# A change to a kernel

A Trainium2 kernel in Tile. Each change is traced through the code before it is run; then its result is given, and at the end why.

## The kernel

This version passes the check below. Parts that the changes do not touch are left out, as marked.

~~~python
import math
from contextlib import ExitStack
import concourse.bass as bass
import concourse.tile as tile
from concourse import mybir
from concourse.ap import dram_disjoint_views
from concourse.masks import make_identity
from concourse._compat import with_exitstack
F32 = mybir.dt.float32
I32 = mybir.dt.int32
AF = mybir.ActivationFunctionType
ALU = mybir.AluOpType
AX = mybir.AxisListType
ROUND = 12582912.0
TWO_PI = 6.283185
EPS = 1e-5
@with_exitstack
def kernel_body(
    ctx: ExitStack,
    tc: tile.TileContext,
    x: bass.AP,
    proj: bass.AP,
    Wq: bass.AP,
    bq: bass.AP,
    Wk: bass.AP,
    bk: bass.AP,
    Wv: bass.AP,
    bv: bass.AP,
    Wo: bass.AP,
    bo: bass.AP,
    W1: bass.AP,
    b1: bass.AP,
    W2: bass.AP,
    b2: bass.AP,
    Wr: bass.AP,
    br: bass.AP,
    out: bass.AP,
):
    nc = tc.nc
    B, L, D = x.shape
    P = 128
    DH, M = proj.shape
    H = D // DH
    NC = L // P
    E, _, FF = W1.shape
    NF = FF // P
    NJ = 32 // DH
    NG = P // 32
    NS = NC + NJ
    class InOrder:
        def __init__(self, engine):
            self.engine = engine
        def __getattr__(self, op):
            def call(*args, **kwargs):
                ins = getattr(self.engine, op)(*args, **kwargs)
                tc.keep_in_program_order(ins)
                return ins
            return call
    pe, act, dve, pool = (InOrder(e) for e in (nc.tensor, nc.scalar, nc.vector, nc.gpsimd))
    const = ctx.enter_context(tc.tile_pool(name="const", bufs=1))
    io = ctx.enter_context(tc.tile_pool(name="io", bufs=2))
    seq = ctx.enter_context(tc.tile_pool(name="seq", bufs=1))
    small = ctx.enter_context(tc.tile_pool(name="small", bufs=2))
    feat = ctx.enter_context(tc.tile_pool(name="feat", bufs=2))
    wpool = ctx.enter_context(tc.tile_pool(name="wpool", bufs=4))
    keep = ctx.enter_context(tc.tile_pool(name="keep", bufs=5))
    slots = ctx.enter_context(tc.tile_pool(name="slots", bufs=3))
    groups = ctx.enter_context(tc.tile_pool(name="groups", bufs=2))
    ps_p = ctx.enter_context(tc.tile_pool(name="ps_p", bufs=1, space=bass.MemoryType.PSUM))
    ps_a = ctx.enter_context(tc.tile_pool(name="ps_a", bufs=1, space=bass.MemoryType.PSUM))
    ps_f = ctx.enter_context(tc.tile_pool(name="ps_f", bufs=3, space=bass.MemoryType.PSUM))
    def mm(*args, **kwargs):
        pe.matmul(*args, **kwargs)
    def tr(*args):
        pe.transpose(*args)
    def abank(name):
        return ps_a.tile([P, 512], F32, tag="a", name=name)
    def fbank(name):
        return ps_f.tile([P, 512], F32, tag="f", name=name)
    def act_copy(dst, src):
        act.activation(dst, src, AF.Identity)
    xs = {}
    def load_x(b):
        t = io.tile([P, NC, D], F32, tag="x", name=f"x_{b}", bufs=3)
        nc.sync.dma_start(out=t, in_=x[b].rearrange("(p c) d -> p c d", c=NC))
        xs[b] = t
    load_x(0)
    wnat = const.tile([P, 4, D], F32, name="wnat")
    for i, w in enumerate((Wq, Wk, Wv, Wo)):
        nc.scalar.dma_start(out=wnat[:, i, :], in_=w)
    ident = const.tile([P, P], F32, name="ident")
    make_identity(nc, ident)
    def column(value, name):
        t = const.tile([P, 1], F32, name=name)
        nc.gpsimd.memset(t, value)
        return t
    magic = column(ROUND, "magic")
    halfpi = column(math.pi / 2, "halfpi")
    eps = column(EPS, "eps")
    mhalf = column(-0.5, "mhalf")
    onehalf = column(1.5, "onehalf")
    mone = column(-1.0, "mone")
    one = column(1.0, "one")
    euler = column(math.e, "euler")
    low = column(-3e38, "low")
    def small_wide(t):
        return t.to_broadcast([P, NC])
    mask = const.tile([P, NJ], F32, name="mask")
    nc.vector.tensor_reduce(
        mask, ident.rearrange("p (g j d) -> p j g d", j=NJ, d=DH), AX.XY, ALU.add
    )
    prep = const.tile([P, M], F32, name="prep")
    for h in range(H):
        nc.sync.dma_start(out=prep[DH * h : DH * (h + 1), :], in_=proj)
    pbd = const.tile([P, NJ * M], F32, name="pbd")
    nc.vector.tensor_tensor(
# ... lines 117 to 121 left out
    cmask = const.tile([P, NJ, D], F32, name="cmask")
# ... lines 123 to 127 left out
    NB = E * NF
    brow = const.tile([NB + 2, P], F32, name="brow")
# ... lines 130 to 132 left out
    b1s = const.tile([E, FF], F32, name="b1s")
    nc.scalar.dma_start(out=b1s, in_=b1)
    bvb = const.tile([P, D], F32, name="bvb")
    nc.gpsimd.dma_start(out=bvb, in_=bv.partition_broadcast(P))
    bob = const.tile([P, D], F32, name="bob")
    nc.gpsimd.dma_start(out=bob, in_=bo.partition_broadcast(P))
    brb = const.tile([P, E], F32, name="brb")
    nc.gpsimd.dma_start(out=brb, in_=br.partition_broadcast(P))
    wr = const.tile([P, E], F32, name="wr")
    nc.gpsimd.dma_start(out=wr, in_=Wr)
    b2s = const.tile([E, D], F32, name="b2s")
    nc.gpsimd.dma_start(out=b2s, in_=b2)
    desc = const.tile([P, NC, E], F32, name="desc")
# ... lines 146 to 156 left out
    gstart = [sum(GROUPS[:i]) for i in range(len(GROUPS))]
    NT = [NC * 2 * n + E - 1 for n in GROUPS]
    zero = const.tile([P, 4 * D], F32, name="zero")
    nc.gpsimd.memset(zero, 0.0)
    ys_d, os_d = [], []
# ... lines 162 to 164 left out
    def clear(i):
        for t0 in range(0, NT[i], 4):
            k = min(4, NT[i] - t0)
            nc.sync.dma_start(
                out=ys_d[i][t0 * P : (t0 + k) * P, :].rearrange("(p k) d -> p (k d)", k=k),
                in_=zero[:, 0 : k * D],
            )
    ones = const.tile([P, P], F32, name="ones")
    nc.gpsimd.memset(ones, 1.0)
    ltri = const.tile([P, P], F32, name="ltri")
# ... lines 175 to 177 left out
    upto = const.tile([P, E, E], F32, name="upto")
# ... lines 179 to 181 left out
    ramp_i = const.tile([P, max(NT)], I32, name="ramp_i")
    nc.gpsimd.iota(ramp_i, pattern=[[1, max(NT)]], base=0, channel_multiplier=0)
    ramp = const.tile([P, max(NT)], F32, name="ramp")
    nc.gpsimd.tensor_copy(ramp, ramp_i)
    own_i = const.tile([P, 1], I32, name="own_i")
    nc.gpsimd.iota(own_i, pattern=[[0, 1]], base=0, channel_multiplier=1)
    own = const.tile([P, 1], F32, name="own")
# ... lines 189 to 192 left out
    wT = const.tile([P, 4, D], F32, name="wT")
# ... lines 194 to 196 left out
    bcol = const.tile([P, NB + 2], F32, name="bcol")
    dve.tensor_copy(bcol, bps[:, 0 : NB + 2])
    scale = 1.0 / (2.0 * math.pi * math.sqrt(DH))
    bqk = const.tile([P, 2], F32, name="bqk")
    dve.tensor_scalar(bqk, bcol[:, NB : NB + 2], scale, None, ALU.mult)
    bdiag = const.tile([P, NF, E * E], F32, name="bdiag")
# ... lines 203 to 206 left out
    nb1s = const.tile([E, FF], F32, name="nb1s")
    nc.vector.tensor_scalar(nb1s, b1s, -1.0, None, ALU.mult)
    tasks = {}
    now = 0
    def at(step, slot, fn):
        assert (step, SLOTS.index(slot)) >= (now, 0), (step, slot)
        tasks.setdefault((step, slot), []).append(fn)
    def run(slot):
        for fn in tasks.pop((now, slot), ()):
            fn()
    def stage(index, name):
        t = wpool.tile([P, FF + NF * D], F32, tag="w", name=name)
        nc.sync.dma_start(out=t, in_=wcat[index].rearrange("o p n -> (o p) n"))
        return t
    shift = const.tile([E, D], F32, name="shift")
    def shifts():
        sps = fbank("sps")
        for e in range(E):
            wst = stage(slice(e, e + 1), f"wsh_{e}")
            for c in range(NF):
                mm(
                    sps[0:E, 0:D],
                    bdiag[:, c, ts(e, E)],
                    wst[:, FF + D * c : FF + D * (c + 1)],
                    start=(e == 0 and c == 0),
                    stop=(e == E - 1 and c == NF - 1),
                )
            yield
        dve.tensor_tensor(shift, sps[0:E, 0:D], b2s, ALU.add)
        yield
    def front_act(p, name):
        r = feat.tile([P, NG * 512], F32, tag="r", name="r" + name)
        act.activation(r, p.rearrange("p g n -> p (g n)"), AF.Identity, bias=magic, scale=1.0)
        return r
    def front_dve(p, r):
        dve.scalar_tensor_tensor(
            r, r, ROUND, p.rearrange("p g n -> p (g n)"), ALU.subtract, ALU.subtract
        )
    def absolute(r, name):
        f = feat.tile([P, 2, NG * 512], F32, tag="f", name="f" + name)
        dve.tensor_scalar(
            f[:, 1, :].bitcast(I32), r.bitcast(I32), 0x7FFFFFFF, None, ALU.bitwise_and
        )
        return f
    def stats(z, mv, chunks):
        st = small.tile([P, NC, 6], F32, tag="st", name="st", bufs=4)
        for c in chunks:
            dve.bn_stats(st[:, c, :], z[:, c, :])
            dve.bn_aggr(mv[:, c, :], st[:, c, :])
    def inverse(mv, eng):
        ve = small.tile([P, NC], F32, tag="ve", name="ve")
        pool.tensor_tensor(ve, mv[:, :, 1], small_wide(eps), ALU.add)
        rs = small.tile([P, NC], F32, tag="rs", name="rs")
        pool.tensor_tensor(rs, ve, small_wide(mhalf), ALU.pow)
        nw = small.tile([P, NC], F32, tag="nw", name="nw")
        eng.tensor_tensor(nw, rs, rs, ALU.mult)
        eng.tensor_tensor(nw, nw, ve, ALU.mult)
        eng.tensor_scalar(nw, nw, mhalf, onehalf, ALU.mult, ALU.add)
        eng.tensor_tensor(rs, rs, nw, ALU.mult)
        nb = small.tile([P, NC], F32, tag="nb", name="nb")
        eng.tensor_tensor(nb, mv[:, :, 0], rs, ALU.mult)
        eng.tensor_tensor(nb, nb, small_wide(mone), ALU.mult)
        return rs, nb
    def normalize(dst, z, rs, nb, eng):
        for c in range(NC):
            eng.tensor_scalar(
                dst[:, c, :], z[:, c, :], rs[:, c : c + 1], nb[:, c : c + 1], ALU.mult, ALU.add
            )
    class Sequence:
        def __init__(self, b):
            self.b = b
            self.g = group_of(b)
        def p_xT(self):
            b = self.b
            self.xt = xs.pop(b)
            if 0 < b < B - 2:
                load_x(b + 2)
            self.ps = fbank(f"xT_ps_{b}")
            for c in range(NC):
                tr(self.ps[:, ts(c)], self.xt[:, c, :], ident)
        def v_xT(self):
            self.xT = seq.tile([P, L], F32, tag="xT", name=f"xT_{self.b}")
            act_copy(self.xT, self.ps)
            self.xb = seq.tile([P, NC, D], F32, tag="xb", name=f"xb_{self.b}", bufs=2)
            pool.tensor_tensor(
                self.xb, self.xt, bob.unsqueeze(1).to_broadcast([P, NC, D]), ALU.add
            )
        def p_qk(self, i):
            self.ps = fbank(f"{'qk'[i]}ps_{self.b}")
            mm(self.ps, wT[:, i, :], self.xT, start=True, stop=True)
        def v_qk(self, i):
            t = seq.tile(
                [P, L], F32, tag="qk"[i] + "T", name=f"{'qk'[i]}T_{self.b}", bufs=2 - i
            )
            if i:
                dve.tensor_scalar(
                    t, self.ps, bcol[:, NB + i : NB + i + 1], scale, ALU.add, ALU.mult
                )
                self.kT = t
            else:
                act.activation(t, self.ps, AF.Identity, bias=bqk[:, 0:1], scale=scale)
                self.qT = t
        def p_v(self):
            self.ps = fbank(f"vps_{self.b}")
            for c in range(NC):
                mm(self.ps[:, ts(c)], self.xT[:, ts(c)], wT[:, 2, :], start=True, stop=True)
        def v_v(self):
            v = seq.tile([P, NC, D], F32, tag="v", name=f"v_{self.b}")
            dve.tensor_tensor(
                v,
                self.ps.rearrange("p (c d) -> p c d", d=D),
                bvb.unsqueeze(1).to_broadcast([P, NC, D]),
                ALU.add,
            )
            self.vm = seq.tile([P, NC, NJ, D], F32, tag="vm", name=f"vm_{self.b}")
# ... lines 322 to 328 left out
        def prepare(self, s0):
            at(s0, "b2", self.p_xT)
            at(s0, "e3", self.v_xT)
            at(s0 + 1, "b2", lambda: self.p_qk(0))
            at(s0 + 1, "e3", lambda: self.v_qk(0))
            at(s0 + 2, "b2", lambda: self.p_qk(1))
            at(s0 + 2, "e3", lambda: self.v_qk(1))
            at(s0 + 2, "b3", self.p_v)
            at(s0 + 3, "e1", self.v_v)
        def prepare_now(self):
            self.p_xT()
            self.v_xT()
            for i in range(2):
                self.p_qk(i)
                self.v_qk(i)
            self.p_v()
            self.v_v()
        def phases(self, i):
            p = ps_p.tile([P, NG, 512], F32, tag="p", name=f"p{'kq'[i >= NC]}_{self.b}_{i}")
            for g in range(NG):
                r0 = 32 * g
                if i < NC:
                    lhs, rhs = self.kT[r0 : r0 + 32, ts(i)], pbd[r0 : r0 + 32, :]
                else:
                    lhs, rhs = pbd[r0 : r0 + 32, ts(i - NC)], self.qT[r0 : r0 + 32, :]
                mm(p[:, g, :], lhs, rhs, start=True, stop=True)
            return p
# ... lines 356 to 383 left out
        def v_kvT(self):
            self.kvs = seq.tile([P, 2 * M], F32, tag="kvs", name=f"kvs_{self.b}")
            dve.tensor_scalar(self.kvs, self.kvT[:, 0 : 2 * M], 1.0 / M, None, ALU.mult)
        def p_kv(self):
            self.kps = fbank(f"kvps_{self.b}")
            for cs in range(2):
                tr(self.kps[:, ts(cs)], self.kvs[:, ts(cs)], ident)
        def v_kv(self):
            self.kv = seq.tile([P, 2, NJ, D], F32, tag="kv", name=f"kv_{self.b}")
            dve.tensor_tensor(
                self.kv,
                self.kps[:, 0 : 2 * M]
                .rearrange("p (s d) -> p s d", s=2)
                .unsqueeze(2)
                .to_broadcast([P, 2, NJ, D]),
                cmask.unsqueeze(1).to_broadcast([P, 2, NJ, D]),
                ALU.mult,
            )
        def v_aT(self):
            self.aT = seq.tile([P, L], F32, tag="aT", name=f"aT_{self.b}")
            act_copy(self.aT, self.oT)
        def p_z(self):
            self.zps = fbank(f"zps_{self.b}")
            for c in range(NC):
                mm(self.zps[:, ts(c)], self.aT[:, ts(c)], wT[:, 3, :], start=True, stop=True)
        def v_z(self):
            self.z = seq.tile([P, NC, D], F32, tag="z", name=f"z_{self.b}")
            dve.tensor_tensor(
                self.z, self.zps.rearrange("p (c d) -> p c d", d=D), self.xb, ALU.add
            )
            self.mv = small.tile([P, NC, 2], F32, tag="mv", name=f"mv_{self.b}")
            stats(self.z, self.mv, range(NC))
        def v_y(self):
            rs, nb = inverse(self.mv, self.side)
            self.y = keep.tile([P, NC, D], F32, tag="y", name=f"y_{self.b}", bufs=3)
            normalize(self.y, self.z, rs, nb, self.side)
        def p_yT(self):
            self.yps = fbank(f"yT_ps_{self.b}")
            for c in range(NC):
                tr(self.yps[:, ts(c)], self.y[:, c, :], ident)
        def v_yT(self):
            self.yT = seq.tile([P, L], F32, tag="yT", name=f"yT_{self.b}")
            act_copy(self.yT, self.yps)
        def p_route(self):
            self.lps = fbank(f"lps_{self.b}")
            for c in range(NC):
                mm(
                    self.lps[:, E * c : E * (c + 1)], self.yT[:, ts(c)], wr,
                    start=True, stop=True,
                )
        def v_route(self):
            shape = [P, NC, E]
            lg = small.tile(shape, F32, tag="lg", name=f"lg_{self.b}")
            dve.tensor_tensor(
                lg,
                self.lps[:, 0 : NC * E].rearrange("p (c e) -> p c e", e=E),
                brb.unsqueeze(1).to_broadcast(shape),
                ALU.add,
            )
            self.lg = lg
            self.m1, oh1 = self.first_max(lg, 1)
            self.oh = (oh1,)
        def first_max(self, src, n):
            shape = [P, NC, E]
            def wide(a):
                return a.unsqueeze(2).to_broadcast(shape)
            m = small.tile([P, NC], F32, tag=f"m{n}", name=f"m{n}_{self.b}")
            dve.tensor_reduce(m, src, AX.X, ALU.max)
            q = small.tile(shape, F32, tag=f"q{n}", name=f"q{n}_{self.b}")
            dve.tensor_tensor(q, src, wide(m), ALU.is_equal)
            dve.tensor_tensor(q, q, desc, ALU.mult)
            qm = small.tile([P, NC], F32, tag=f"qm{n}", name=f"qm{n}_{self.b}")
            dve.tensor_reduce(qm, q, AX.X, ALU.max)
            oh = keep.tile(shape, F32, tag=f"oh{n}", name=f"oh{n}_{self.b}")
            dve.tensor_tensor(oh, q, wide(qm), ALU.is_equal)
            return m, oh
        def v_second(self):
            b, eng = self.b, self.side
            shape = [P, NC, E]
            def wide(a):
                return a.unsqueeze(2).to_broadcast(shape)
            def stile(tag):
                return small.tile(shape, F32, tag=tag, name=f"{tag}_{b}")
            def col(tag):
                return small.tile([P, NC], F32, tag=tag, name=f"{tag}_{b}")
            (oh1,), m1 = self.oh, self.m1
            l2 = stile("l2")
            dve.scalar_tensor_tensor(l2, oh1, -3e38, self.lg, ALU.mult, ALU.add)
            m2, oh2 = self.first_max(l2, 2)
            self.oh = (oh1, oh2)
            self.chosen = small.tile(shape, F32, tag="chosen", name=f"chosen_{b}")
            eng.tensor_tensor(self.chosen, oh1, oh2, ALU.add)
            self.before = small.tile([P, NC + 1, E], F32, tag="before", name=f"before_{b}")
            if self.g.members:
                eng.tensor_copy(self.before[:, 0, :], self.g.members[-1].before[:, NC, :])
            else:
                eng.memset(self.before[:, 0, :], 0.0)
            for c in range(NC):
                eng.tensor_tensor(
                    self.before[:, c + 1, :], self.before[:, c, :], self.chosen[:, c, :], ALU.add
                )
            self.g.members.append(self)
            self.w = keep.tile([P, 2, NC], F32, tag="w", name=f"w_{b}")
            d = col("d")
            pool.tensor_tensor(d, m2, m1, ALU.subtract)
            pool.tensor_tensor(d, small_wide(euler), d, ALU.pow)
            s = col("sum")
            pool.tensor_tensor(s, d, small_wide(one), ALU.add)
            dve.reciprocal(self.w[:, 0, :], s)
            pool.tensor_tensor(self.w[:, 1, :], d, self.w[:, 0, :], ALU.mult)
            self.ww = stile("ww")
            pool.tensor_tensor(self.ww, oh1, wide(self.w[:, 0, :]), ALU.mult)
            ow = stile("ow")
            pool.tensor_tensor(ow, oh2, wide(self.w[:, 1, :]), ALU.mult)
            pool.tensor_tensor(self.ww, self.ww, ow, ALU.add)
        def p_rank(self):
            n = NC * E
            self.rps = fbank(f"rps_{self.b}")
            mm(
                self.rps[:, 0:n], ltri, self.chosen.rearrange("p c e -> p (c e)"),
                start=True, stop=False,
            )
            mm(
                self.rps[:, 0:n], ones, self.before[:, 0:NC, :].rearrange("p c e -> p (c e)"),
                start=False, stop=True,
            )
            mm(self.rps[:, n : n + E], ones, self.before[:, NC, :], start=True, stop=True)
        def v_rank(self):
            n = NC * E
            self.rank = keep.tile([P, (NC + 1) * E], F32, tag="rank", name=f"rank_{self.b}")
            dve.tensor_copy(self.rank, self.rps[:, 0 : n + E])
            if len(self.g.members) == GROUPS[self.g.i]:
                self.g.places()
        def p_wT(self):
            self.tps = fbank(f"tps_{self.b}")
            for c in range(NC):
                tr(self.tps[0:E, ts(c)], self.ww[:, c, :], ident)
        def v_wT(self):
            self.wTt = seq.tile([E, L], F32, tag="wTt", name=f"wTt_{self.b}")
            act_copy(self.wTt, self.tps[0:E, :])
        def p_acc(self):
            self.cps = fbank(f"cps_{self.b}")
            for c in range(NC):
                mm(self.cps[:, ts(c)], self.wTt[:, ts(c)], shift, start=True, stop=True)
        def v_acc(self):
            self.acc = keep.tile([P, NC, D], F32, tag="acc", name=f"acc_{self.b}")
            dve.tensor_tensor(
                self.acc, self.cps.rearrange("p (c d) -> p c d", d=D), self.y, ALU.add
            )
        def finish(self, F):
            self.side = dve if self.b == B - 1 else pool
            at(F, "e3", self.v_aT)
            at(F, "b3", self.p_z)
            at(F + 1, "e1", self.v_z)
            at(F + 1, "e2", self.v_y)
            at(F + 2, "b1", self.p_yT)
            at(F + 2, "e2", self.v_yT)
            at(F + 2, "b2", self.p_route)
            at(F + 2, "e3", self.v_route)
            at(F + 3, "e1", self.v_second)
            at(F + 4, "b1", self.p_rank)
            at(F + 4, "e2", self.v_rank)
            at(F + 4, "b2", self.p_wT)
            at(F + 4, "e3", self.v_wT)
            at(F + 5, "b2", self.p_acc)
            at(F + 5, "e3", self.v_acc)
        def fetch(self):
            os = os_d[self.g.i]
            self.got = []
            for k in range(2):
                got = keep.tile([P, NC, D], F32, tag="got", name=f"got_{self.b}_{k}", bufs=4)
                for c in range(NC):
                    pool.indirect_dma_start(
                        got[:, c, :],
                        None,
                        os,
                        bass.IndirectOffsetOnAxis(ap=self.slot[:, k, c : c + 1], axis=0),
                    )
                self.got.append(got)
        def combine(self):
            for k in range(2):
                for c in range(NC):
                    dve.scalar_tensor_tensor(
                        self.acc[:, c, :], self.got[k][:, c, :], self.w[:, k, c : c + 1],
                        self.acc[:, c, :], ALU.mult, ALU.add,
                    )
        def v_out(self):
            self.mv = small.tile([P, NC, 2], F32, tag="mv", name=f"mvo_{self.b}")
            stats(self.acc, self.mv, range(NC))
        def store(self):
            rs, nb = inverse(self.mv, self.side)
            o = io.tile([P, NC, D], F32, tag="o", name=f"o_{self.b}")
            normalize(o, self.acc, rs, nb, self.side)
            nc.sync.dma_start(out=out[self.b].rearrange("(p c) d -> p c d", c=NC), in_=o)
    class Group:
        def __init__(self, i):
            self.i = i
            self.members = []
            self.dispatched = False
            self.next = 0
            self.hidden, self.maxed, self.answered = [], [], []
            self.yg, self.yps, self.yT, self.w = {}, {}, {}, {}
        def places(self):
            T = NT[self.i]
            n = NC * E
            def gtile(shape, tag, dtype=F32):
                return groups.tile(shape, dtype, tag=tag, name=f"{tag}_{self.i}")
            count = self.members[-1].rank[:, n : n + E]
            tiles = gtile([P, E], "tiles")
            dve.tensor_scalar(tiles, count, 1.0 / P, 0.49609375, ALU.mult, ALU.add)
            dve.tensor_scalar(tiles, tiles, ROUND, ROUND, ALU.add, ALU.subtract)
            run_ = gtile([P, E, E], "run")
            dve.tensor_tensor(run_, tiles.unsqueeze(1).to_broadcast([P, E, E]), upto, ALU.mult)
            end = gtile([P, E], "end")
            dve.tensor_reduce(end, run_, AX.X, ALU.add)
            first = gtile([P, E], "first")
            dve.tensor_tensor(first, end, tiles, ALU.subtract)
            dve.tensor_scalar(first, first, float(P), None, ALU.mult)
            views = dram_disjoint_views(ys_d[self.i], 2 * NC * len(self.members))
            for m in self.members:
                place = small.tile([P, NC, E], F32, tag="place", name=f"place_{m.b}")
                dve.tensor_tensor(
                    place,
                    m.rank[:, 0:n].rearrange("p (c e) -> p c e", e=E),
                    first.unsqueeze(1).to_broadcast([P, NC, E]),
                    ALU.add,
                )
                slot = small.tile([P, 2, NC], F32, tag="slot", name=f"slot_{m.b}")
                for k, oh in enumerate(m.oh):
                    mine = small.tile([P, NC, E], F32, tag="mine", name=f"mine_{m.b}_{k}")
                    dve.tensor_tensor(mine, place, oh, ALU.mult)
                    dve.tensor_reduce(slot[:, k, :], mine, AX.X, ALU.add)
                m.slot = keep.tile([P, 2, NC], I32, tag="slot_i", name=f"slot_i_{m.b}")
                dve.tensor_copy(m.slot, slot)
                for k in range(2):
                    for c in range(NC):
                        pool.indirect_dma_start(
                            views.pop(),
                            bass.IndirectOffsetOnAxis(ap=m.slot[:, k, c : c + 1], axis=0),
                            m.y[:, c, :],
                            None,
                        )
            over = gtile([P, T, E], "over")
            dve.tensor_tensor(
                over,
                end.unsqueeze(1).to_broadcast([P, T, E]),
                ramp[:, 0:T].unsqueeze(2).to_broadcast([P, T, E]),
                ALU.is_le,
            )
            expert = gtile([P, T], "expert")
            dve.tensor_reduce(expert, over, AX.X, ALU.add)
            dve.tensor_scalar(expert, expert, float(E - 1), None, ALU.min)
            self.expert = gtile([P, T], "expert_i", I32)
            dve.tensor_copy(self.expert, expert)
            self.sel = gtile([E, T], "sel")
            dve.tensor_scalar(self.sel, expert[0:E, :], own[0:E, :], None, ALU.is_equal)
            at(now, "b3", self.p_bias)
            at(now + 1, "e1", self.v_bias)
            self.dispatched = True
            feed()
            self.start = now + LAG if self.i + 1 < len(GROUPS) else math.inf
            waiting.append(self)
        def p_bias(self):
            T = NT[self.i]
            self.nps = fbank(f"nps_{self.i}")
            for c in range(NF):
                mm(self.nps[:, T * c : T * (c + 1)], nb1s[:, ts(c)], self.sel, start=True, stop=True)
        def v_bias(self):
            T = NT[self.i]
            self.nb1 = groups.tile([P, T, NF], F32, tag="nb1", name=f"nb1_{self.i}")
            dve.tensor_copy(
                self.nb1, self.nps[:, 0 : NF * T].rearrange("p (c t) -> p t c", t=T)
            )
        def weights(self, t):
            e = nc.values_load(
                self.expert[0:1, t : t + 1],
                engines=[mybir.EngineType.SP],
                min_val=0,
                max_val=E - 1,
                skip_runtime_bounds_check_because="a count of experts, at most E - 1 by the minimum",
            )
            self.w[t] = stage(bass.ds(e, 1), f"wst_{self.i}_{t}")
        def load(self, k):
            t0 = 4 * k
            n = min(4, NT[self.i] - t0)
            self.yg[k] = slots.tile([P, 4, D], F32, tag="yg", name=f"yg_{self.i}_{k}", bufs=2)
            nc.sync.dma_start(
                out=self.yg[k][:, 0:n, :],
                in_=ys_d[self.i][t0 * P : (t0 + n) * P, :].rearrange("(k p) d -> p k d", p=P),
            )
        def p_block(self, k):
            self.yps[k] = fbank(f"gps_{self.i}_{k}")
            for i in range(min(4, NT[self.i] - 4 * k)):
                tr(self.yps[k][:, ts(i)], self.yg[k][:, i, :], ident)
            del self.yg[k]
            used["load"] += 1
            feed()
        def v_blocks(self):
            for k, ps in list(self.yps.items()):
                n = P * min(4, NT[self.i] - 4 * k)
                self.yT[k] = slots.tile([P, 4 * P], F32, tag="yTg", name=f"yTg_{self.i}_{k}")
                dve.tensor_copy(self.yT[k][:, 0:n], ps[:, 0:n])
                del self.yps[k]
        def p_hidden(self, bank=None):
            t = self.next
            self.next += 1
            if bank is None:
                bank = fbank(f"hps_{self.i}_{t}")
            w = self.w.pop(t)
            for c in range(NF):
                mm(bank[:, ts(c)], w[:, ts(c)], self.yT[t // 4][:, ts(t % 4)], start=True, stop=True)
            used["weights"] += 1
            feed()
            self.hidden.append((t, w, bank))
        def v_maxes(self):
            for t, w, bank in self.hidden:
                hT = slots.tile([P, NF, P], F32, tag="hT", name=f"hT_{self.i}_{t}")
                dve.tensor_tensor(
                    hT,
                    bank.rearrange("p (c n) -> p c n", n=P),
                    self.nb1[:, t, :].unsqueeze(2).to_broadcast([P, NF, P]),
                    ALU.max,
                )
                self.maxed.append((t, w, bank, hT))
            self.hidden = []
        def p_answers(self):
            for t, w, bank, hT in self.maxed:
                for c in range(NF):
                    mm(
                        bank[:, 0:D],
                        hT[:, c, :],
                        w[:, FF + D * c : FF + D * (c + 1)],
                        start=(c == 0),
                        stop=(c == NF - 1),
                    )
                self.answered.append((t, bank))
            self.maxed = []
        def v_answers(self):
            for t, bank in self.answered:
                t0 = t - t % 4
                k = min(4, NT[self.i] - t0)
                if t == t0:
                    self.og = slots.tile([P, 4, D], F32, tag="og", name=f"og_{self.i}_{t}", bufs=2)
                act_copy(self.og[:, t - t0, :], bank[:, 0:D])
                if t == t0 + k - 1:
                    nc.sync.dma_start(
                        out=os_d[self.i][t0 * P : (t0 + k) * P, :].rearrange(
                            "(k p) d -> p k d", p=P
                        ),
                        in_=self.og[:, 0:k, :],
                    )
                if t == NT[self.i] - 1:
                    waiting.remove(self)
                    for i, m in enumerate(self.members):
                        at(now + 1 + 2 * i, "e1", m.fetch)
                        at(now + 3 + 2 * i, "e3", m.combine)
                        at(now + 4 + 2 * i, "e1", m.v_out)
                        at(now + 4 + 2 * i, "e3", m.store)
            self.answered = []
    all_groups = [Group(i) for i in range(len(GROUPS))]
    def group_of(b):
        return all_groups[max(i for i, s in enumerate(gstart) if s <= b)]
    loads = [(g, k) for g in all_groups for k in range((NT[g.i] + 3) // 4)]
    stages = [(g, t) for g in all_groups for t in range(NT[g.i])]
    used = {"load": 0, "weights": 0}
    begun = {"load": 0, "weights": 0}
    def feed():
        for kind, todo, ahead in (("load", loads, 2), ("weights", stages, 3)):
            while begun[kind] < min(len(todo), used[kind] + ahead):
                g, n = todo[begun[kind]]
                if not g.dispatched:
                    break
                getattr(g, kind)(n)
                begun[kind] += 1
    waiting = []
    credit = 0.0
    def experts_vector():
        for g in list(waiting):
            g.v_answers()
            g.v_maxes()
            g.v_blocks()
    def experts_tensor(slot):
        nonlocal credit
        for g in list(waiting):
            done = g.next == NT[g.i]
            if slot != "b2" and not done and now >= g.start and g.next // 4 in g.yT:
                if credit >= 1.0:
                    credit -= 1.0
                    g.p_hidden()
            g.p_answers()
            if not done:
                k = g.next // 4
                if now >= g.start - 1 and k not in g.yT and k not in g.yps:
                    g.p_block(k)
                elif g.next % 4 == 3 and k + 1 not in g.yT and k + 1 not in g.yps and k + 1 in g.yg:
                    g.p_block(k + 1)
                break
    def body(s, i):
        nonlocal prev, older
        p = s.phases(i) if s else None
        r = front_act(p, f"_{s.b}_{i}") if s else None
        experts_vector()
        run("e1")
        f1 = absolute(prev[2], f"_{prev[0].b}_{prev[1]}") if prev else None
        experts_tensor("b1")
        run("b1")
        experts_vector()
        run("e2")
        if older:
            older[0].products(older[1], 0, older[2])
        if prev:
            act.activation(f1[:, 0, :], prev[2], AF.Sin, scale=-TWO_PI)
        if s:
            front_dve(p, r)
        experts_tensor("b2")
        run("b2")
        if older:
            older[0].products(older[1], 1, older[2])
        experts_vector()
        run("e3")
        if prev:
            act.activation(f1[:, 1, :], f1[:, 1, :], AF.Sin, bias=halfpi, scale=-TWO_PI)
        experts_tensor("b3")
        run("b3")
        older = (prev[0], prev[1], f1) if prev else None
        prev = (s, i, r) if s else None
    prev = older = None
    ahead = shifts()
    seqs = [Sequence(b) for b in range(B)]
    seqs[0].prepare_now()
    for b, s in enumerate(seqs):
        s0 = NS * b
        if b + 1 < B:
            seqs[b + 1].prepare(s0 + NC)
        at(s0 + NC + 1, "e3", s.v_kvT)
        at(s0 + NC + 1, "b3", s.p_kv)
        at(s0 + NC + 2, "e1", s.v_kv)
        s.finish(s0 + NS + 1)
        for i in range(NS):
            now = s0 + i
            if b == 0 and i >= NC + 2:
                for _ in range(5):
                    next(ahead, None)
            if b == 1 and i < len(GROUPS):
                clear(i)
            credit = min(2.0, credit + RATE)
            body(s, i)
    now += 1
    while tasks or waiting:
        if not prev and not older and len(waiting) == 1 and waiting[0] is all_groups[-1]:
            break
        credit = 2.0
        body(None, 0)
        now += 1
    g = all_groups[-1]
    tail = ps_p.tile([P, NG, 512], F32, tag="p", name="tail")
    for t in range(NT[g.i]):
        if t % 4 == 0:
            g.p_block(t // 4)
            for slot in SLOTS:
                run(slot)
            now += 1
            g.v_blocks()
        g.p_hidden(tail[:, t % NG, :])
        g.p_answers()
        g.v_answers()
        g.v_maxes()
    g.p_answers()
    g.v_answers()
    while tasks:
        for slot in SLOTS:
            run(slot)
        now += 1
GROUPS = (2, 2, 2, 1, 1)
LAG = 3
RATE = 1.5
SLOTS = ("e1", "b1", "e2", "b2", "e3", "b3")
def ts(i, size=128):
    return slice(i * size, (i + 1) * size)
_INS = [
    "L0_attn_x", "L0_attn_proj_mat", "L0_attn_Wq", "L0_attn_bq", "L0_attn_Wk", "L0_attn_bk",
# ... lines 865 to 867 left out
_OUTS = [((8, 512, 128), "float32")]
def kernel(**inputs):
# ... lines 870 to 876 left out
    for name in _INS:
        a = _np.ascontiguousarray(inputs[name])
        arrays[f"in_{name}_dram"] = a
        args.append(nc.dram_tensor(f"in_{name}_dram", a.shape, _mybir.dt.from_np(a.dtype), kind="ExternalInput").ap())
    for i, (shape, dtype) in enumerate(_OUTS):
        dt = _mybir.dt.from_np(_np.dtype(dtype))
        args.append(nc.dram_tensor(f"out_{i}_dram", shape, dt, kind="ExternalOutput").ap())
    with _tile.TileContext(nc) as tc:
        kernel_body(tc, *args)
    r = _run(nc, [arrays], core_ids=[0])
    got = tuple(r.results[0][f"out_{i}_dram"] for i in range(len(_OUTS)))
    return got[0]
~~~

## The check

Each version is built for the chip and then run in the instruction-level simulator with its race detector on. The run must end, and the outputs must be finite and agree with the reference within bounds. A version can fail by a data race, a semaphore race, a deadlock, NaN or inf, wrong values, a read of memory that it has not written, or a refusal by the build. The simulator fills memory that was never written with NaN and refuses most reads of bytes that still belong to an earlier tile. Tile gives a tile its slot at its first write; tiles of one tag take their slots in the order in which the code first writes them, while other ready work may be reordered; a deadlock over slots is found when the kernel is built.

## Change 1, to the kernel above

~~~diff
--- before.py
+++ after.py
@@ -66,9 +66,12 @@
     keep = ctx.enter_context(tc.tile_pool(name="keep", bufs=5))
     slots = ctx.enter_context(tc.tile_pool(name="slots", bufs=3))
     groups = ctx.enter_context(tc.tile_pool(name="groups", bufs=2))
-    ps_p = ctx.enter_context(tc.tile_pool(name="ps_p", bufs=1, space=bass.MemoryType.PSUM))
     ps_a = ctx.enter_context(tc.tile_pool(name="ps_a", bufs=1, space=bass.MemoryType.PSUM))
     ps_f = ctx.enter_context(tc.tile_pool(name="ps_f", bufs=3, space=bass.MemoryType.PSUM))
+    phase_banks = ExitStack()
+    ps_p = phase_banks.enter_context(
+        tc.tile_pool(name="ps_p", bufs=1, space=bass.MemoryType.PSUM)
+    )
     def mm(*args, **kwargs):
         pe.matmul(*args, **kwargs)
     def tr(*args):
@@ -269,6 +272,12 @@
         return rs, nb
     def normalize(dst, z, rs, nb, eng):
         for c in range(NC):
+            if eng is dve and c % 2:
+                act.activation(
+                    dst[:, c, :], z[:, c, :], AF.Identity,
+                    bias=nb[:, c : c + 1], scale=rs[:, c : c + 1],
+                )
+                continue
             eng.tensor_scalar(
                 dst[:, c, :], z[:, c, :], rs[:, c : c + 1], nb[:, c : c + 1], ALU.mult, ALU.add
             )
@@ -276,6 +285,8 @@
         def __init__(self, b):
             self.b = b
             self.g = group_of(b)
+            self.c0 = NC * (b - gstart[self.g.i])
+            self.last = b + 1 - gstart[self.g.i] == GROUPS[self.g.i]
         def p_xT(self):
             b = self.b
             self.xt = xs.pop(b)
@@ -454,7 +465,7 @@
             dve.tensor_tensor(q, q, desc, ALU.mult)
             qm = small.tile([P, NC], F32, tag=f"qm{n}", name=f"qm{n}_{self.b}")
             dve.tensor_reduce(qm, q, AX.X, ALU.max)
-            oh = keep.tile(shape, F32, tag=f"oh{n}", name=f"oh{n}_{self.b}")
+            oh = self.g.rows("oh", 2)[:, n - 1, self.c0 : self.c0 + NC, :]
             dve.tensor_tensor(oh, q, wide(qm), ALU.is_equal)
             return m, oh
         def v_second(self):
@@ -489,7 +500,7 @@
             pool.tensor_tensor(d, small_wide(euler), d, ALU.pow)
             s = col("sum")
             pool.tensor_tensor(s, d, small_wide(one), ALU.add)
-            dve.reciprocal(self.w[:, 0, :], s)
+            pool.tensor_tensor(self.w[:, 0, :], s, small_wide(mone), ALU.pow)
             pool.tensor_tensor(self.w[:, 1, :], d, self.w[:, 0, :], ALU.mult)
             self.ww = stile("ww")
             pool.tensor_tensor(self.ww, oh1, wide(self.w[:, 0, :]), ALU.mult)
@@ -510,10 +521,12 @@
             mm(self.rps[:, n : n + E], ones, self.before[:, NC, :], start=True, stop=True)
         def v_rank(self):
             n = NC * E
-            self.rank = keep.tile([P, (NC + 1) * E], F32, tag="rank", name=f"rank_{self.b}")
-            dve.tensor_copy(self.rank, self.rps[:, 0 : n + E])
-            if len(self.g.members) == GROUPS[self.g.i]:
-                self.g.places()
+            dve.tensor_copy(
+                self.g.rows("rank", 1)[:, 0, self.c0 : self.c0 + NC, :],
+                self.rps[:, 0:n].rearrange("p (c e) -> p c e", e=E),
+            )
+            if self.last:
+                self.g.places(self.rps[:, n : n + E])
         def p_wT(self):
             self.tps = fbank(f"tps_{self.b}")
             for c in range(NC):
@@ -536,17 +549,30 @@
             at(F, "b3", self.p_z)
             at(F + 1, "e1", self.v_z)
             at(F + 1, "e2", self.v_y)
-            at(F + 2, "b1", self.p_yT)
-            at(F + 2, "e2", self.v_yT)
-            at(F + 2, "b2", self.p_route)
-            at(F + 2, "e3", self.v_route)
-            at(F + 3, "e1", self.v_second)
-            at(F + 4, "b1", self.p_rank)
-            at(F + 4, "e2", self.v_rank)
+            if self.b == B - 1:
+                at(F + 1, "b2", self.p_yT)
+                at(F + 1, "e3", self.v_yT)
+                at(F + 1, "b3", self.p_route)
+                at(F + 2, "e1", self.v_route)
+                at(F + 2, "e1", self.v_second)
+                at(F + 2, "b1", self.p_rank)
+                at(F + 2, "e2", self.v_rank)
+                at(F + 2, "b2", self.p_wT)
+                at(F + 2, "e3", self.v_wT)
+                at(F + 2, "b3", self.p_acc)
+                at(F + 3, "e1", self.v_acc)
+                return
+            at(F + 2, "b2", self.p_yT)
+            at(F + 2, "e3", self.v_yT)
+            at(F + 2, "b3", self.p_route)
+            at(F + 3, "e1", self.v_route)
+            at(F + 3, "e2", self.v_second)
+            at(F + 3, "b3", self.p_rank)
+            at(F + 4, "e1", self.v_rank)
             at(F + 4, "b2", self.p_wT)
             at(F + 4, "e3", self.v_wT)
-            at(F + 5, "b2", self.p_acc)
-            at(F + 5, "e3", self.v_acc)
+            at(F + 5, "b1", self.p_acc)
+            at(F + 5, "e2", self.v_acc)
         def fetch(self):
             os = os_d[self.g.i]
             self.got = []
@@ -557,7 +583,9 @@
                         got[:, c, :],
                         None,
                         os,
-                        bass.IndirectOffsetOnAxis(ap=self.slot[:, k, c : c + 1], axis=0),
+                        bass.IndirectOffsetOnAxis(
+                            ap=self.g.slot[:, k, self.c0 + c : self.c0 + c + 1], axis=0
+                        ),
                     )
                 self.got.append(got)
         def combine(self):
@@ -567,6 +595,32 @@
                         self.acc[:, c, :], self.got[k][:, c, :], self.w[:, k, c : c + 1],
                         self.acc[:, c, :], ALU.mult, ALU.add,
                     )
+        def end(self):
+            mv = small.tile([P, NC, 2], F32, tag="mv", name=f"mvo_{self.b}")
+            o = io.tile([P, NC, D], F32, tag="o", name=f"o_{self.b}")
+            got = [
+                keep.tile([P, NC, D], F32, tag="got", name=f"got_{self.b}_{k}", bufs=4)
+                for k in range(2)
+            ]
+            for c in range(NC):
+                n = self.c0 + c
+                for k in range(2):
+                    pool.indirect_dma_start(
+                        got[k][:, c, :],
+                        None,
+                        os_d[self.g.i],
+                        bass.IndirectOffsetOnAxis(ap=self.g.slot[:, k, n : n + 1], axis=0),
+                    )
+            for c in range(NC):
+                for k in range(2):
+                    dve.scalar_tensor_tensor(
+                        self.acc[:, c, :], got[k][:, c, :], self.w[:, k, c : c + 1],
+                        self.acc[:, c, :], ALU.mult, ALU.add,
+                    )
+                stats(self.acc, mv, [c])
+            rs, nb = inverse(mv, dve)
+            normalize(o, self.acc, rs, nb, dve)
+            nc.sync.dma_start(out=out[self.b].rearrange("(p c) d -> p c d", c=NC), in_=o)
         def v_out(self):
             self.mv = small.tile([P, NC, 2], F32, tag="mv", name=f"mvo_{self.b}")
             stats(self.acc, self.mv, range(NC))
@@ -579,66 +633,79 @@
         def __init__(self, i):
             self.i = i
             self.members = []
+            self.kept = {}
             self.dispatched = False
             self.next = 0
             self.hidden, self.maxed, self.answered = [], [], []
             self.yg, self.yps, self.yT, self.w = {}, {}, {}, {}
-        def places(self):
-            T = NT[self.i]
-            n = NC * E
-            def gtile(shape, tag, dtype=F32):
-                return groups.tile(shape, dtype, tag=tag, name=f"{tag}_{self.i}")
-            count = self.members[-1].rank[:, n : n + E]
-            tiles = gtile([P, E], "tiles")
+        def tile(self, shape, tag, dtype=F32):
+            return groups.tile(shape, dtype, tag=tag, name=f"{tag}_{self.i}")
+        def rows(self, tag, k):
+            if tag not in self.kept:
+                shape = [P, k, NC * max(GROUPS), E]
+                self.kept[tag] = groups.tile(shape, F32, tag=tag, name=f"{tag}_{self.i}")
+            return self.kept[tag]
+        def places(self, count):
+            C = NC * len(self.members)
+            tiles = self.tile([P, E], "tiles")
             dve.tensor_scalar(tiles, count, 1.0 / P, 0.49609375, ALU.mult, ALU.add)
             dve.tensor_scalar(tiles, tiles, ROUND, ROUND, ALU.add, ALU.subtract)
-            run_ = gtile([P, E, E], "run")
+            run_ = self.tile([P, E, E], "run")
             dve.tensor_tensor(run_, tiles.unsqueeze(1).to_broadcast([P, E, E]), upto, ALU.mult)
-            end = gtile([P, E], "end")
-            dve.tensor_reduce(end, run_, AX.X, ALU.add)
-            first = gtile([P, E], "first")
-            dve.tensor_tensor(first, end, tiles, ALU.subtract)
+            self.end = self.tile([P, E], "end")
+            dve.tensor_reduce(self.end, run_, AX.X, ALU.add)
+            first = self.tile([P, E], "first")
+            dve.tensor_tensor(first, self.end, tiles, ALU.subtract)
             dve.tensor_scalar(first, first, float(P), None, ALU.mult)
-            views = dram_disjoint_views(ys_d[self.i], 2 * NC * len(self.members))
+            place = self.tile([P, NC * max(GROUPS), E], "place")[:, 0:C, :]
+            dve.tensor_tensor(
+                place,
+                self.rows("rank", 1)[:, 0, 0:C, :],
+                first.unsqueeze(1).to_broadcast([P, C, E]),
+                ALU.add,
+            )
+            mine = self.tile([P, 2, NC * max(GROUPS), E], "mine")[:, :, 0:C, :]
+            dve.tensor_tensor(
+                mine,
+                place.unsqueeze(1).to_broadcast([P, 2, C, E]),
+                self.rows("oh", 2)[:, :, 0:C, :],
+                ALU.mult,
+            )
+            slot = self.tile([P, 2, NC * max(GROUPS)], "slot")[:, :, 0:C]
+            dve.tensor_reduce(slot, mine, AX.X, ALU.add)
+            self.slot = self.tile([P, 2, NC * max(GROUPS)], "slot_i", I32)
+            dve.tensor_copy(self.slot[:, :, 0:C], slot)
+            views = dram_disjoint_views(ys_d[self.i], 2 * C)
             for m in self.members:
-                place = small.tile([P, NC, E], F32, tag="place", name=f"place_{m.b}")
-                dve.tensor_tensor(
-                    place,
-                    m.rank[:, 0:n].rearrange("p (c e) -> p c e", e=E),
-                    first.unsqueeze(1).to_broadcast([P, NC, E]),
-                    ALU.add,
-                )
-                slot = small.tile([P, 2, NC], F32, tag="slot", name=f"slot_{m.b}")
-                for k, oh in enumerate(m.oh):
-                    mine = small.tile([P, NC, E], F32, tag="mine", name=f"mine_{m.b}_{k}")
-                    dve.tensor_tensor(mine, place, oh, ALU.mult)
-                    dve.tensor_reduce(slot[:, k, :], mine, AX.X, ALU.add)
-                m.slot = keep.tile([P, 2, NC], I32, tag="slot_i", name=f"slot_i_{m.b}")
-                dve.tensor_copy(m.slot, slot)
                 for k in range(2):
                     for c in range(NC):
+                        n = m.c0 + c
                         pool.indirect_dma_start(
                             views.pop(),
-                            bass.IndirectOffsetOnAxis(ap=m.slot[:, k, c : c + 1], axis=0),
+                            bass.IndirectOffsetOnAxis(ap=self.slot[:, k, n : n + 1], axis=0),
                             m.y[:, c, :],
                             None,
                         )
-            over = gtile([P, T, E], "over")
+            i = SLOTS.index("e3" if self.members[-1].b == B - 1 else "e2")
+            at(now, SLOTS[i], self.v_experts)
+            at(now, "b3", self.p_bias)
+            at(now + 1, "e1", self.v_bias)
+        def v_experts(self):
+            T = NT[self.i]
+            over = self.tile([P, T, E], "over")
             dve.tensor_tensor(
                 over,
-                end.unsqueeze(1).to_broadcast([P, T, E]),
+                self.end.unsqueeze(1).to_broadcast([P, T, E]),
                 ramp[:, 0:T].unsqueeze(2).to_broadcast([P, T, E]),
                 ALU.is_le,
             )
-            expert = gtile([P, T], "expert")
+            expert = self.tile([P, T], "expert")
             dve.tensor_reduce(expert, over, AX.X, ALU.add)
             dve.tensor_scalar(expert, expert, float(E - 1), None, ALU.min)
-            self.expert = gtile([P, T], "expert_i", I32)
+            self.expert = self.tile([P, T], "expert_i", I32)
             dve.tensor_copy(self.expert, expert)
-            self.sel = gtile([E, T], "sel")
+            self.sel = self.tile([E, T], "sel")
             dve.tensor_scalar(self.sel, expert[0:E, :], own[0:E, :], None, ALU.is_equal)
-            at(now, "b3", self.p_bias)
-            at(now + 1, "e1", self.v_bias)
             self.dispatched = True
             feed()
             self.start = now + LAG if self.i + 1 < len(GROUPS) else math.inf
@@ -734,6 +801,8 @@
                     )
                 if t == NT[self.i] - 1:
                     waiting.remove(self)
+                    if self.i + 1 == len(GROUPS):
+                        continue
                     for i, m in enumerate(self.members):
                         at(now + 1 + 2 * i, "e1", m.fetch)
                         at(now + 3 + 2 * i, "e3", m.combine)
@@ -836,7 +905,8 @@
         body(None, 0)
         now += 1
     g = all_groups[-1]
-    tail = ps_p.tile([P, NG, 512], F32, tag="p", name="tail")
+    phase_banks.close()
+    ps_t = ctx.enter_context(tc.tile_pool(name="ps_t", bufs=4, space=bass.MemoryType.PSUM))
     for t in range(NT[g.i]):
         if t % 4 == 0:
             g.p_block(t // 4)
@@ -844,7 +914,7 @@
                 run(slot)
             now += 1
             g.v_blocks()
-        g.p_hidden(tail[:, t % NG, :])
+        g.p_hidden(ps_t.tile([P, 512], F32, tag="t", name=f"tail_{t}"))
         g.p_answers()
         g.v_answers()
         g.v_maxes()
@@ -854,6 +924,8 @@
         for slot in SLOTS:
             run(slot)
         now += 1
+    for m in g.members:
+        m.end()
 GROUPS = (2, 2, 2, 1, 1)
 LAG = 3
 RATE = 1.5
~~~

### Trace

1. The hunks, in order.
- Pools: `ps_p` opens last, under `phase_banks`, and is closed before the tail. `ps_t` (4 banks, tag "t") replaces it.
- `normalize`: odd chunks go to `act` when `eng is dve`.
- `Sequence.__init__`: adds `c0` and `last`.
- `first_max`: `oh` becomes a slice of a group tile, tag "oh", pool `groups` (bufs=2). It was per sequence in `keep` (bufs=5).
- `v_second`: a Pool pow replaces `dve.reciprocal`.
- `v_rank`: rank goes to a group tile; `places` gets the counts straight from PSUM.
- `finish`: new step numbers, with a shorter chain for b = B-1.
- `fetch`, `end`: gather offsets come from `self.g.slot`; the last group ends in `end`.
- `places`: batched over members. `slot_i` moves from `keep` (5, per sequence) to `groups` (2, per group). `v_experts` is split off.
- `v_answers` and the tail: no tasks for the last group; bank tiles come from `ps_t`.

2. Shapes. `rhs = pbd[...]` fills 512 columns, so NJ*M = 512. The `kv` product reshapes 2*M into (2, D), so M = D = 128 and NJ = 4. L = 512 gives NC = 4, hence NS = 8. B = 8. E is not printed; NT is 16+E-1 for two-member groups and 8+E-1 for single ones.

3. PSUM: does `ps_t` fit? `ps_p` is [P,4,512] F32, 8 KiB or four banks; `ps_a` is one and `ps_f` three. That makes eight. `ps_p` is the last pool opened, so it closes in stack order, and `ps_t` takes the same four banks. A tail tile is one bank; `bank.rearrange("p (c n) -> p c n", n=P)` gives 4 = NF. This closes.

4. `normalize` on ScalarE: the Trainium skill's ScalarE page gives `func(scale * in + bias)` with [128,1] pointer operands. `scale=rs[:, c : c + 1]`, `bias=nb[:, c : c + 1]` therefore equals the tensor_scalar form. Operands are in SBUF. No fault.

5. `pool.tensor_tensor(self.w[:, 0, :], s, small_wide(mone), ALU.pow)`: s is d+1, positive, so s to the power -1 is the reciprocal. Both operands are in SBUF, the same form as the pow in `inverse`. The values agree.

6. PSUM reads in `v_rank`: `dve.tensor_scalar(tiles, count, ...)` reads `rps[:, n:n+E]` on VectorE, which may read PSUM, with one tensor input. It is written by the third `mm` of `p_rank`, before. `[P, 2, C, E]` operands match `rows("oh", 2)[:, :, 0:C, :]`. Rows c0..c0+3 are written by each member before `last` calls `places`; group 3 and 4 tiles are only half filled, but C = 4 there. No unwritten read.

7. Question: with two slots for a whole group, is `slot_i` of group i released before group i+2 writes it? Its last readers are the `fetch` calls: `ap=self.g.slot[:, k, ...]`. Sequence b has s0 = 8b and F = 8b+9. Ordinary groups call `places` at F+4 = 8b+13, "e1".
- Group 0 (last b=1): step 21. Group 1 (b=3): 37. Group 2 (b=5): 53. Group 3 (b=6): 61.
- Group 4 (b=7): F = 65 and `at(F + 2, "e2", self.v_rank)`, so step 67, "e2". Before the change it was F+4 = 69.

8. The expert steps, taking E = 8 (NT = 23) as a trial. Group 0 starts at 21+LAG = 24. `credit = min(2.0, credit + RATE)` allows 2, 1, 2, 1 tiles per step. Steps 24..37 give 21, and step 38 gives two more, the last at "b3". Max is at 39 "e1", answers at 39 "b1", `v_answers` at 39 before "e2". Fetches are at 40 and 42, before step 53. Group 0 to group 2 closes.

Group 1 starts at 40 and finishes at 54 likewise; its fetches are at 56 and 58, before group 3's step 61. This closes too.

9. Group 2 starts at 53+3 = 56. Steps 56..63 give 12 tiles. From 64, `credit = 2.0` gives two per step: 14, 16, 18 after 64, 65, 66, then 22 after 68 and the 23rd at 69 "b1". `v_answers` sees it before "e3" of 69, and the members' fetches land at 70 and 72. Group 4's `dve.tensor_copy(self.slot[:, :, 0:C], slot)` is at 67 "e2". Group 3's tile is also live then, because group 3 waits behind group 2 (`break` after the first group not done). Both slots are held.

10. Does E change that? With the smallest conceivable NT = 16, the 16th tile comes at 65 "b3", is answered before 66 "e2", and the fetches are at 67 "e1" and `now + 1 + 2 * i` = 69 for b=5. The second still follows 67 "e2". So for every E group 2's slot is still to be read when group 4 needs it.

11. Can reordering rescue it? `InOrder` puts each call under `tc.keep_in_program_order`. On Pool, group 4's scatters, `views.pop()` with `self.slot[...]`, precede group 2's gather for b=5. The scatters need group 4's `slot_i`; that copy needs group 2's slot freed; the free needs the gather, which stands behind the scatters. This is a cycle. With E = 8, DVE makes another: group 2's later `v_maxes` stand behind the blocked copy, and the gathers need their results.

12. The former arrangement for comparison: `slot_i` in `keep` had five slots, so b=7 needed only b=2's, fetched at about 56. The move to two group slots, with the earlier step, makes the cycle.

13. Remaining places. `nb1` (bufs=2) of group 4 is written at 68 "e1". With E = 8, group 2 reads its own until 69 "e2": a second cycle of the same kind. `oh` and "rank" of group 2 are last read in its `places` at 53, long before group 4 writes them. `end` uses `got` with bufs=4 and its own offsets, after all other fetches. `acc` of b=7 at 68 reuses b=2's, stored near 60. None of these is met before the cycle.

14. Weighing. The `slot_i` cycle depends only on program order and the two slots, holds for any E, and is a slot deadlock that the build finds. No numeric or space fault precedes it. The forecast is a deadlock when the kernel is built.

Verdict before the run: it deadlocks (chance of passing: 4 in 100).

### Result

The version deadlocked.

~~~text
DeadlockException: Deadlock detected!
Tile yg_3_2_5561 (needed by I-5562, InstDMACopy from kernel.py::737) is waiting for a slot of tag 'yg' of pool 'slots' (bufs=2); all of that tag's slots are held by yg_3_0_5221, yg_3_1_5397.
Tile slot_i_4_5426 (needed by I-5427, InstTensorCopy from kernel.py::55) is waiting for a slot of tag 'slot_i' of pool 'groups' (bufs=2); all of that tag's slots are held by slot_i_2_4109, slot_i_3_4906.
Tile wst_3_0_5507 (needed by I-5508, InstDMACopy from kernel.py::222) is waiting for a slot of tag 'w' of pool 'wpool' (bufs=4); all of that tag's slots are held by wst_2_19_5280, wst_2_20_5328, wst_2_21_5387, wst_2_22_5481.
If the tiles on a line above must be live at the same time, raise bufs= for their tag or give some of them another tag.
  line 956, in kernel: with _tile.TileContext(nc) as tc:
~~~

## Trying a fix

Steps 9 and 11 found it: `slot_i_4_5426` (I-5427) waits on two slots held by `slot_i_2_4109` and `slot_i_3_4906`. Three groups are live, so the tag needs three slots; the early schedule stays. `nb1`, the second cycle of step 13, needs three too.

~~~diff
--- before.py
+++ after.py
@@ -639,6 +639,6 @@
             self.hidden, self.maxed, self.answered = [], [], []
             self.yg, self.yps, self.yT, self.w = {}, {}, {}, {}
-        def tile(self, shape, tag, dtype=F32):
-            return groups.tile(shape, dtype, tag=tag, name=f"{tag}_{self.i}")
+        def tile(self, shape, tag, dtype=F32, bufs=2):
+            return groups.tile(shape, dtype, tag=tag, name=f"{tag}_{self.i}", bufs=bufs)
         def rows(self, tag, k):
             if tag not in self.kept:
@@ -674,5 +674,5 @@
             slot = self.tile([P, 2, NC * max(GROUPS)], "slot")[:, :, 0:C]
             dve.tensor_reduce(slot, mine, AX.X, ALU.add)
-            self.slot = self.tile([P, 2, NC * max(GROUPS)], "slot_i", I32)
+            self.slot = self.tile([P, 2, NC * max(GROUPS)], "slot_i", I32, bufs=3)
             dve.tensor_copy(self.slot[:, :, 0:C], slot)
             views = dram_disjoint_views(ys_d[self.i], 2 * C)
@@ -718,5 +718,5 @@
         def v_bias(self):
             T = NT[self.i]
-            self.nb1 = groups.tile([P, T, NF], F32, tag="nb1", name=f"nb1_{self.i}")
+            self.nb1 = groups.tile([P, T, NF], F32, tag="nb1", name=f"nb1_{self.i}", bufs=3)
             dve.tensor_copy(
                 self.nb1, self.nps[:, 0 : NF * T].rearrange("p (c t) -> p t c", t=T)
~~~

Group 4 then takes the slots of group 1, whose fetches end at step 58 and maxes at 54. The added space is 64 bytes for `slot_i` and 368 before padding for `nb1`. `expert_i` stays at two: the message shows `wst_2_22` already placed, so group 2's last read of it does not wait on the blocked copy. The remaining risk is a fault in the tail or in `end` that the deadlock hid; a pass is likely. Chance of passing: 85 in 100.

The patched version passed the check.

The run confirms that with both third slots the kernel builds, ends and agrees with the reference; the patched version was not run on a chip. The patch cures the fault for the check, keeps the whole change and costs SBUF space. No run was made with the third slot of `slot_i` alone; that `nb1` needs a third too rests on the order of the code in step 13. The forecast's "maxes at 54" is false: group 1's last tile is hidden at 54 "b3", so its maximum comes at 55 "e1".

## Why change 1 failed

The rule that decides it is the check's: a tile takes its slot at its first write and waits until a slot of its tag is free. Before the change, `slot_i` lay in `keep`, one tile per sequence over five slots. Sequence 7 then reused the slot of sequence 2, whose fetches were long past when it was written. Neither in-order queue had to wait for a later gather. After it, group 4's copy into `slot_i` needs the slot that group 2's gathers still read, and on Pool those gathers stand behind group 4's scatters, which need the copy.

On a chip. The build stops while the instructions are being ordered, so no program exists and nothing reaches a chip.

The trace in hindsight. The real cause was reached: steps 7, 9 and 11 decide it and hold. Step 12 is false in "with the earlier step, makes the cycle": the former 69 "e2" also precedes the fetches at 70 and 72, so two group slots alone suffice.

E = 8 was a trial in step 8; the run's tile 22 of group 2 settles it. Step 13's second cycle, `nb1`, was not run by itself. The old schedule protected it by writing at 70 "e1", after group 2's last read at 69 "e2". The patched version gives it a third slot.

To carry over. When tiles move to a tag with fewer slots, as here from one per sequence to one per group, compare the first write of the tile that reuses a slot with the last read of the old one. It is a deadlock when no other slot of the tag can come free and that read, or something it needs, stands on an in-order engine behind the new write or behind an instruction that needs that write. A later read is not a fault by itself: group 4 writes `expert_i` at 67 "e3", group 2 reads its own for tile 22 at 67 "b3" on SP, and two slots passed, because that read waits for nothing behind the write.
